# A change to a kernel

A Trainium2 kernel in Tile. Each change is traced through the code before it is run; then its result is given, and at the end why.

## The kernel

This version passes the check below.

~~~python
from contextlib import ExitStack
import concourse.bass as bass
import concourse.tile as tile
from concourse import mybir
from concourse.bass import ds
from concourse.bass_isa import ReduceOp
from concourse.masks import make_identity
from concourse._compat import with_exitstack
F32 = mybir.dt.float32
F16 = mybir.dt.float16
BF16 = mybir.dt.bfloat16
I32 = mybir.dt.int32
U16 = mybir.dt.uint16
U32 = mybir.dt.uint32
AF = mybir.ActivationFunctionType
ALU = mybir.AluOpType
AX = mybir.AxisListType
PSUM = bass.MemoryType.PSUM
BIG = 1.0e30
SLOPE = 0.2
EPS = 1.0e-5
@with_exitstack
def gnn_ffn_kernel(
    ctx: ExitStack,
    tc: tile.TileContext,
    x: bass.AP,
    src: bass.AP,
    dst: bass.AP,
    gW1: bass.AP,
    ga_src1: bass.AP,
    ga_dst1: bass.AP,
    gb1: bass.AP,
    gW2: bass.AP,
    ga_src2: bass.AP,
    ga_dst2: bass.AP,
    gb2: bass.AP,
    Wqkv: bass.AP,
    Wproj: bass.AP,
    Wrouter: bass.AP,
    W1: bass.AP,
    W2: bass.AP,
    ln1_g: bass.AP,
    ln1_b: bass.AP,
    ln2_g: bass.AP,
    ln2_b: bass.AP,
    out: bass.AP,
):
    nc = tc.nc
    N, D = x.shape
    E = src.shape[0]
    P = 128
    T = 125
    NT = N // T
    DC = D // P
    DH = D // 2
    H, HD = 12, 64
    NE = Wrouter.shape[1]
    FF = W1.shape[2]
    FC = FF // P
    SUB = 8
    GE = SUB * P
    NG = -(-E // GE)
    assert NT * T == N and DC * P == D and FC * P == FF and DH <= 512
    BANKS = [(c, min(512, N - c)) for c in range(0, N, 512)]
    NCK = len(BANKS)
    CW = -(-N // NCK)
    CHUNKS = [(c, min(CW, N - c)) for c in range(0, N, CW)]
    const = ctx.enter_context(tc.tile_pool(name="const", bufs=1))
    big = ctx.enter_context(tc.tile_pool(name="big", bufs=1))
    wpool = ctx.enter_context(tc.tile_pool(name="w", bufs=1))
    small = ctx.enter_context(tc.tile_pool(name="small", bufs=3))
    ident = const.tile([P, P], F32, name="ident")
    make_identity(nc, ident)
    eps = const.tile([P, 1], F32, name="eps")
    nc.vector.memset(eps, EPS)
    iota8 = const.tile([T, NE], F32, name="iota8")
    nc.gpsimd.iota(iota8, pattern=[[1, NE]], base=0, channel_multiplier=0,
                   allow_small_or_imprecise_dtypes=True)
    def load_big_weight(w, name):
        t = wpool.tile([P, DC, D], F32, tag="w", name=name)
        nc.sync.dma_start(t, w.rearrange("(c p) f -> p c f", p=P))
        return t
    def ln_stats(row):
        st = small.tile([T, 2, 6], F32, tag="st", name="st")
        for s in range(2):
            nc.vector.bn_stats(st[:, s, :], row[:, s * DH:(s + 1) * DH])
        mv = small.tile([T, 2], F32, tag="mv", name="mv")
        nc.vector.bn_aggr(mv, st.rearrange("p a b -> p (a b)"))
        sd = small.tile([T, 1], F32, tag="sd", name="sd")
        nc.scalar.activation(sd, mv[:, 1:2], AF.Sqrt, bias=eps[:T])
        rstd = small.tile([T, 1], F32, tag="rstd", name="rstd")
        nc.vector.reciprocal(rstd, sd)
        return mv[:, 0:1], rstd
    def ln_apply(o, row, mean, rstd):
        nc.vector.tensor_scalar(o, row, mean, rstd, ALU.subtract, ALU.mult)
    def transpose_rows(psum, row, evict):
        for c0 in range(0, DC, 3):
            pt = psum.tile([P, 4, P], F32, tag="tr", name="ptr")
            for c in range(c0, c0 + 3):
                nc.tensor.transpose(pt[:, c - c0, :T], row[:, c * P:(c + 1) * P], ident[:T, :T])
            evict(c0, 3, pt)
    xs = big.tile([T, NT, D], F32, tag="X", name="xs")
    with tc.tile_pool(name="cnt", bufs=1) as cpool:
        cnt = cpool.tile([T, NT, N], U16, name="cnt")
        with tc.tile_pool(name="edge", bufs=1) as ep, \
                tc.tile_pool(name="onehot", bufs=2) as op, \
                tc.tile_pool(name="eps1", bufs=1, space=PSUM) as eps1, \
                tc.tile_pool(name="eps2", bufs=2, space=PSUM) as eps2:
            rows = {}
            for name, e, pad, eng in (("d", dst, N - 1, nc.sync), ("s", src, -1, nc.scalar)):
                ri = ep.tile([NG, GE], I32, name=f"ri_{name}")
                nc.vector.memset(ri, pad)
                full = E // GE
                eng.dma_start(ri[:full], e[0:full * GE].rearrange("(g e) -> g e", e=GE))
                if full < NG:
                    eng.dma_start(ri[full:NG, 0:E - full * GE],
                                  e[full * GE:E].rearrange("(g e) -> g e", g=1))
                rf = ep.tile([NG, GE], F32, name=f"rf_{name}")
                nc.vector.tensor_copy(rf, ri)
                rows[name] = rf
            for t in range(NT):
                eng = nc.sync if t % 2 == 0 else nc.scalar
                eng.dma_start(xs[:, t, :], x[t * T:(t + 1) * T, :])
            gw = load_big_weight(gW1, "gw1")
            iota = ep.tile([P, N], F16, name="iota")
            nc.gpsimd.iota(iota, pattern=[[1, N]], base=0, channel_multiplier=0,
                           allow_small_or_imprecise_dtypes=True)
            mx = ep.tile([NG, 2], F32, name="mx")
            nc.vector.tensor_reduce(mx[:, 0:1], rows["d"], AX.X, ALU.max)
            nc.vector.tensor_reduce(mx[:, 1:2], rows["d"], AX.X, ALU.min)
            first = ep.tile([NG, NT], F32, name="first")
            nc.gpsimd.iota(first, pattern=[[T, NT]], base=0, channel_multiplier=0,
                           allow_small_or_imprecise_dtypes=True)
            gup = ep.tile([NG, 1], F32, name="gup")
            nc.gpsimd.iota(gup, pattern=[[0, 1]], base=1, channel_multiplier=1,
                           allow_small_or_imprecise_dtypes=True)
            gdn = ep.tile([NG, 1], F32, name="gdn")
            nc.gpsimd.iota(gdn, pattern=[[0, 1]], base=NG, channel_multiplier=-1,
                           allow_small_or_imprecise_dtypes=True)
            ta = ep.tile([NG, NT], F32, name="ta")
            nc.vector.tensor_scalar(ta, first, mx[:, 0:1], None, ALU.is_le)
            tb = ep.tile([NG, NT], F32, name="tb")
            nc.vector.tensor_scalar(tb, first, float(T), mx[:, 1:2], ALU.add, ALU.is_gt)
            nc.vector.tensor_mul(ta, ta, tb)
            span = ep.tile([P, 2, NT], F32, name="span")
            nc.vector.memset(span, 0.0)
            nc.vector.tensor_scalar(span[:NG, 0, :], ta, gdn, None, ALU.mult)
            nc.vector.tensor_scalar(span[:NG, 1, :], ta, gup, None, ALU.mult)
            spanr = ep.tile([P, 2, NT], F32, name="spanr")
            nc.gpsimd.partition_all_reduce(
                spanr.rearrange("p a b -> p (a b)"), span.rearrange("p a b -> p (a b)"), P, ReduceOp.max)
            nc.vector.tensor_scalar(spanr[0:1, 0, :], spanr[0:1, 0, :], -1.0, float(NG), ALU.mult, ALU.add)
            nc.vector.tensor_tensor(spanr[0:1, 0, :], spanr[0:1, 0, :], spanr[0:1, 1, :], ALU.min)
            spani = ep.tile([1, 2, NT], I32, name="spani")
            nc.vector.tensor_copy(spani, spanr[0:1])
            col = {}
            for name in ("d", "s"):
                pe = eps1.tile([P, SUB, NG], F32, tag="pe", name=f"pe_{name}")
                for k in range(SUB):
                    nc.tensor.transpose(pe[:, k, :], rows[name][:, k * P:(k + 1) * P], ident[:NG, :NG])
                ct = ep.tile([P, SUB, NG], F32, name=f"col_{name}")
                nc.vector.tensor_copy(ct, pe)
                col[name] = ct
            nc.vector.memset(cnt, 0)
            for t in range(NT):
                lo = nc.values_load(spani[0:1, 0, t:t + 1], min_val=0, max_val=NG - 1)
                hi = nc.values_load(spani[0:1, 1, t:t + 1], min_val=0, max_val=NG)
                with tc.For_i(lo, hi, 1) as g:
                    ohd = op.tile([P, SUB, T], BF16, tag="ohd", name="ohd")
                    ohs = op.tile([P, SUB, N], BF16, tag="ohs", name="ohs")
                    for k in range(SUB):
                        nc.vector.tensor_scalar(ohd[:, k, :], iota[:, t * T:(t + 1) * T],
                                                col["d"][:, k, ds(g, 1)], None, ALU.is_equal)
                        nc.vector.tensor_scalar(ohs[:, k, :], iota,
                                                col["s"][:, k, ds(g, 1)], None, ALU.is_equal)
                    pc = eps2.tile([T, NCK * 512], F32, tag="pc", name="pc")
                    for k in range(SUB):
                        for c, w in BANKS:
                            nc.tensor.matmul(pc[:, c:c + w], ohd[:, k, :], ohs[:, k, c:c + w],
                                             start=(k == 0), stop=(k == SUB - 1))
                    nc.vector.tensor_tensor(cnt[:, t, :], cnt[:, t, :], pc[:, :N], ALU.add)
            for t in range(NT):
                d = cnt[:, t, t * T:(t + 1) * T]
                nc.vector.tensor_tensor(d, d, ident[:T, :T], ALU.add)
        with tc.tile_pool(name="gwork", bufs=2) as gp, \
                tc.tile_pool(name="gvec", bufs=1) as gv, \
                tc.tile_pool(name="gpo", bufs=2, space=PSUM) as gpo, \
                tc.tile_pool(name="gpt", bufs=3, space=PSUM) as gpt:
            def evict_to(xT, t, func=None):
                def evict(c0, n, pt):
                    o = xT[:, c0:c0 + n, t * T:(t + 1) * T]
                    if func is not None:
                        nc.scalar.activation(o, pt[:, :n, :T], func)
                    elif c0 == 0:
                        nc.scalar.copy(o, pt[:, :n, :T])
                    else:
                        nc.vector.tensor_copy(o, pt[:, :n, :T])
                return evict
            xT = big.tile([P, DC, N], F32, tag="A", name="xnT")
            for t in range(NT):
                mean, rstd = ln_stats(xs[:, t, :])
                xn = gp.tile([T, D], F32, tag="row", name="xn")
                ln_apply(xn, xs[:, t, :], mean, rstd)
                transpose_rows(gpt, xn, evict_to(xT, t))
            def gat_layer(layer, xT, w, a_src, a_dst, b):
                vec = gv.tile([T, 3, D], F32, tag="vec", name=f"vec{layer}")
                for i, a in enumerate((a_src, a_dst, b)):
                    nc.scalar.dma_start(vec[:, i, :], bass.AP(tensor=a.tensor, offset=a.offset,
                                                              ap=[[0, T], [1, D]]))
                h = big.tile([T, NT, D], F32, tag="B", name=f"h{layer}")
                es = gv.tile([T, 2, NT], F32, tag="es", name=f"es{layer}")
                for t in range(NT):
                    po = gpo.tile([T, 2, 512], F32, tag="po", name="ph")
                    for s in range(2):
                        for c in range(DC):
                            nc.tensor.matmul(po[:, s, :DH], xT[:, c, t * T:(t + 1) * T],
                                             w[:, c, s * DH:(s + 1) * DH],
                                             start=(c == 0), stop=(c == DC - 1))
                    nc.scalar.copy(h[:, t, :].rearrange("p (s d) -> p s d", s=2), po[:, :, :DH])
                    for i in range(2):
                        scr = gp.tile([T, D], F32, tag="row", name="scr")
                        nc.vector.scalar_tensor_tensor(scr, h[:, t, :], 1.0, vec[:, i, :],
                                                       op0=ALU.mult, op1=ALU.mult,
                                                       accum_out=es[:, i, t:t + 1])
                esb = gv.tile([T, N], F32, tag="esb", name=f"esb{layer}")
                for t0 in range(0, NT, 4):
                    n = min(4, NT - t0)
                    pt = gpt.tile([P, 4, P], F32, tag="tr", name="pes")
                    for t in range(t0, t0 + n):
                        nc.tensor.transpose(pt[:T, t - t0, :T],
                                            es[:, 0, t:t + 1].to_broadcast([T, T]), ident[:T, :T])
                    nc.scalar.copy(esb[:, t0 * T:(t0 + n) * T].rearrange("p (a b) -> p a b", b=T),
                                   pt[:T, :n, :T])
                for t in range(NT):
                    ed = es[:, 1, t:t + 1]
                    e = gp.tile([T, N], F32, tag="e", name="e", bufs=3)
                    nc.vector.tensor_scalar(e, cnt[:, t, :], 0.0, -BIG, ALU.is_equal, ALU.mult)
                    mx = small.tile([T, 1], F32, tag="mx", name="mx")
                    nc.vector.tensor_tensor_reduce(out=e, in0=e, in1=esb, scale=1.0, scalar=-3.0e38,
                                                   op0=ALU.add, op1=ALU.max, accum_out=mx)
                    nm = small.tile([T, 1], F32, tag="nm", name="nm")
                    nc.vector.tensor_scalar(nm, mx, ed, -1.0, ALU.add, ALU.mult)
                    nc.vector.scalar_tensor_tensor(nm, nm, SLOPE, nm, op0=ALU.mult, op1=ALU.min)
                    nc.scalar.activation(e, e, AF.Identity, bias=ed)
                    nc.vector.scalar_tensor_tensor(e, e, SLOPE, e, op0=ALU.mult, op1=ALU.max)
                    nc.scalar.activation(e, e, AF.Exp, bias=nm)
                    z = small.tile([T, 1], F32, tag="z", name="z")
                    nc.vector.scalar_tensor_tensor(e, e, 1.0, cnt[:, t, :], op0=ALU.mult,
                                                   op1=ALU.mult, accum_out=z)
                    rz = small.tile([T, 1], F32, tag="rz", name="rz")
                    nc.vector.reciprocal(rz, z)
                    wT = gp.tile([T, NT, T], F32, tag="wT", name="wT")
                    for j0 in range(0, NT, 4):
                        n = min(4, NT - j0)
                        pt = gpt.tile([P, 4, P], F32, tag="tr", name="pw")
                        for j in range(j0, j0 + n):
                            nc.tensor.transpose(pt[:T, j - j0, :T], e[:, j * T:(j + 1) * T],
                                                ident[:T, :T])
                        if j0 == 4:
                            nc.vector.tensor_copy(wT[:, j0:j0 + n, :], pt[:T, :n, :T])
                        else:
                            nc.scalar.copy(wT[:, j0:j0 + n, :], pt[:T, :n, :T])
                    po = gpo.tile([T, 2, 512], F32, tag="po", name="pagg")
                    for s in range(2):
                        for j in range(NT):
                            nc.tensor.matmul(po[:, s, :DH], wT[:, j, :], h[:, j, s * DH:(s + 1) * DH],
                                             start=(j == 0), stop=(j == NT - 1))
                    o = gp.tile([T, D], F32, tag="row", name="o")
                    nc.vector.scalar_tensor_tensor(
                        o.rearrange("p (s d) -> p s d", s=2), po[:, :, :DH], rz,
                        vec[:, 2, :].rearrange("p (s d) -> p s d", s=2), op0=ALU.mult, op1=ALU.add)
                    yield t, o
            x1T = None
            for t, o in gat_layer(1, xT, gw, ga_src1, ga_dst1, gb1):
                if t == 0:
                    x1T = big.tile([P, DC, N], F32, tag="A", name="x1T")
                    gw = load_big_weight(gW2, "gw2")
                transpose_rows(gpt, o, evict_to(x1T, t, AF.Relu))
            for t, o in gat_layer(2, x1T, gw, ga_src2, ga_dst2, gb2):
                nc.vector.tensor_add(xs[:, t, :], xs[:, t, :], o)
    lnp = const.tile([P, 4, DC], F32, name="lnp")
    for i, a in enumerate((ln1_g, ln1_b, ln2_g, ln2_b)):
        nc.scalar.dma_start(lnp[:, i, :], a.rearrange("(c p) -> p c", p=P))
    wr = const.tile([P, DC, NE], F32, name="wr")
    nc.scalar.dma_start(wr, Wrouter.rearrange("(c p) e -> p c e", p=P))
    st0 = const.tile([T, 2, NT], F32, name="st0")
    with tc.tile_pool(name="att", bufs=2) as ap, \
            tc.tile_pool(name="att1", bufs=1) as ap1, \
            tc.tile_pool(name="aps", bufs=2, space=PSUM) as aps, \
            tc.tile_pool(name="apt", bufs=2, space=PSUM) as apt:
        def affine(xT, t, i):
            def evict(c0, n, pt):
                for c in range(c0, c0 + n):
                    nc.scalar.activation(xT[:, c, t * T:(t + 1) * T], pt[:, c - c0, :T], AF.Identity,
                                         scale=lnp[:, i, c:c + 1], bias=lnp[:, i + 1, c:c + 1])
            return evict
        wv = wpool.tile([P, DC, D], F32, tag="w", name="wv")
        nc.sync.dma_start(wv, Wqkv[:, 2 * D:3 * D].rearrange("(c p) f -> p c f", p=P))
        yT = big.tile([P, DC, N], F32, tag="A", name="yT")
        for t in range(NT):
            mean, rstd = ln_stats(xs[:, t, :])
            nc.vector.tensor_copy(st0[:, 0, t:t + 1], mean)
            nc.vector.tensor_copy(st0[:, 1, t:t + 1], rstd)
            y = ap.tile([T, D], F32, tag="row", name="y")
            ln_apply(y, xs[:, t, :], mean, rstd)
            mean, rstd = ln_stats(y)
            ln_apply(y, y, mean, rstd)
            transpose_rows(apt, y, affine(yT, t, 0))
        v = big.tile([T, NT, D], F32, tag="B", name="v")
        for t in range(NT):
            for s in range(2):
                pv = apt.tile([P, 512], F32, tag="tr", name="pv")
                for c in range(DC):
                    nc.tensor.matmul(pv[:T, :DH], yT[:, c, t * T:(t + 1) * T],
                                     wv[:, c, s * DH:(s + 1) * DH],
                                     start=(c == 0), stop=(c == DC - 1))
                if s == 0:
                    nc.scalar.copy(v[:, t, s * DH:(s + 1) * DH], pv[:T, :DH])
                else:
                    nc.vector.tensor_copy(v[:, t, s * DH:(s + 1) * DH], pv[:T, :DH])
        wp = load_big_weight(Wproj, "wp")
        aT = ap1.tile([P, DC, N], F32, name="aT")
        QG = 2
        for p in range(DC):
            wqk = ap.tile([P, DC, 2, P], F32, tag="wqk", name="wqk")
            for i in range(2):
                nc.sync.dma_start(wqk[:, :, i, :], Wqkv[:, i * D + p * P:i * D + (p + 1) * P].rearrange(
                    "(c p) f -> p c f", p=P))
            qk = ap.tile([P, 2, N], F32, tag="qk", name="qk")
            for i in range(2):
                for c0, w in CHUNKS:
                    pq = apt.tile([P, 512], F32, tag="tr", name="pq")
                    for c in range(DC):
                        nc.tensor.matmul(pq[:, :w], wqk[:, c, i, :], yT[:, c, c0:c0 + w],
                                         start=(c == 0), stop=(c == DC - 1))
                    if i == 0:
                        nc.scalar.mul(qk[:, i, c0:c0 + w], pq[:, :w], HD ** -0.5)
                    else:
                        nc.vector.tensor_copy(qk[:, i, c0:c0 + w], pq[:, :w])
            for q0 in range(0, NT, QG):
                pTs = []
                for hh in range(2):
                    r = hh * HD
                    pT = ap.tile([T, NT, QG * T], F32, tag="pT", name="pT")
                    pTs.append(pT)
                    for qi in range(QG):
                        q = q0 + qi
                        ps = aps.tile([T, NCK * 512], F32, tag="ps", name="ps")
                        for c0, w in BANKS:
                            nc.tensor.matmul(ps[:, c0:c0 + w], qk[r:r + HD, 0, q * T:(q + 1) * T],
                                             qk[r:r + HD, 1, c0:c0 + w], start=True, stop=True)
                        nm = small.tile([T, 1], F32, tag="nm", name="anm")
                        nc.vector.tensor_reduce(nm, ps[:, :N], AX.X, ALU.max, negate=True)
                        e = ap.tile([T, N], F32, tag="e", name="ae")
                        z = small.tile([T, 1], F32, tag="z", name="az")
                        nc.scalar.activation(e, ps[:, :N], AF.Exp, bias=nm, accum_out=z)
                        rz = small.tile([T, 1], F32, tag="rz", name="arz")
                        nc.vector.reciprocal(rz, z)
                        nc.vector.tensor_scalar(e, e, rz, None, ALU.mult)
                        for j0 in range(0, NT, 4):
                            n = min(4, NT - j0)
                            pt = apt.tile([P, 4, P], F32, tag="tr", name="pp")
                            for j in range(j0, j0 + n):
                                nc.tensor.transpose(pt[:T, j - j0, :T], e[:, j * T:(j + 1) * T],
                                                    ident[:T, :T])
                            o = pT[:, j0:j0 + n, qi * T:(qi + 1) * T]
                            if j0 == 4:
                                nc.vector.tensor_copy(o, pt[:T, :n, :T])
                            else:
                                nc.scalar.copy(o, pt[:T, :n, :T])
                pav = apt.tile([P, 512], F32, tag="tr", name="pav")
                for hh in range(2):
                    hd0 = (2 * p + hh) * HD
                    for j in range(NT):
                        nc.tensor.matmul(pav[hh * HD:(hh + 1) * HD, :QG * T], v[:, j, hd0:hd0 + HD],
                                         pTs[hh][:, j, :], start=(j == 0), stop=(j == NT - 1))
                nc.vector.tensor_copy(aT[:, p, q0 * T:(q0 + QG) * T], pav[:, :QG * T])
        y2 = big.tile([T, NT, D], F32, tag="A", name="y2")
        fT = big.tile([P, DC, N], F32, tag="B", name="fT")
        top = const.tile([T, NT, 8], F32, name="top")
        at = const.tile([T, NT, 8], U32, name="at")
        for t in range(NT):
            ln_apply(y2[:, t, :], xs[:, t, :], st0[:, 0, t:t + 1], st0[:, 1, t:t + 1])
            for s in range(2):
                po = apt.tile([P, 512], F32, tag="tr", name="po")
                for c in range(DC):
                    nc.tensor.matmul(po[:T, :DH], aT[:, c, t * T:(t + 1) * T],
                                     wp[:, c, s * DH:(s + 1) * DH],
                                     start=(c == 0), stop=(c == DC - 1))
                o = y2[:, t, s * DH:(s + 1) * DH]
                nc.vector.tensor_add(o, o, po[:T, :DH])
            mean, rstd = ln_stats(y2[:, t, :])
            yn = ap.tile([T, D], F32, tag="row", name="yn")
            ln_apply(yn, y2[:, t, :], mean, rstd)
            transpose_rows(apt, yn, affine(fT, t, 2))
            pl = apt.tile([P, 512], F32, tag="tr", name="pl")
            for c in range(DC):
                nc.tensor.matmul(pl[:T, :NE], fT[:, c, t * T:(t + 1) * T], wr[:, c, :],
                                 start=(c == 0), stop=(c == DC - 1))
            lg = small.tile([T, NE], F32, tag="lg", name="lg")
            nc.vector.tensor_copy(lg, pl[:T, :NE])
            nc.vector.max(top[:, t, :], lg)
            nc.vector.max_index(at[:, t, :], top[:, t, :], lg)
    with tc.tile_pool(name="moe", bufs=2) as mp, \
            tc.tile_pool(name="gate", bufs=1) as gate, \
            tc.tile_pool(name="mph", bufs=4, space=PSUM) as mph, \
            tc.tile_pool(name="mpo", bufs=2, space=PSUM) as mpo:
        we = gate.tile([T, NT, NE], F32, name="we")
        pr = gate.tile([T, 2, NT], F32, name="pr")
        atf = gate.tile([T, 2, NT], F32, name="atf")
        for i in range(2):
            nc.vector.tensor_copy(atf[:, i, :], at[:, :, i])
        nc.vector.tensor_sub(pr[:, 1, :], top[:, :, 1], top[:, :, 0])
        nc.scalar.activation(pr[:, 1, :], pr[:, 1, :], AF.Exp)
        nc.vector.tensor_scalar_add(pr[:, 0, :], pr[:, 1, :], 1.0)
        nc.vector.reciprocal(pr[:, 0, :], pr[:, 0, :])
        nc.vector.tensor_mul(pr[:, 1, :], pr[:, 1, :], pr[:, 0, :])
        oh = gate.tile([T, 2, NT, NE], F32, name="oh")
        for i in range(2):
            nc.vector.tensor_tensor(oh[:, i], iota8[:, None, :].to_broadcast([T, NT, NE]),
                                    atf[:, i, :, None].to_broadcast([T, NT, NE]), ALU.is_equal)
            nc.vector.tensor_tensor(oh[:, i], oh[:, i],
                                    pr[:, i, :, None].to_broadcast([T, NT, NE]), ALU.mult)
        nc.vector.tensor_add(we, oh[:, 0], oh[:, 1])
        for e in range(NE):
            w1 = mp.tile([P, DC, FF], F32, tag="w1", name="w1")
            nc.sync.dma_start(w1, W1[e].rearrange("(c p) f -> p c f", p=P))
            w2 = mp.tile([P, FC, D], F32, tag="w2", name="w2")
            nc.sync.dma_start(w2, W2[e].rearrange("(c p) f -> p c f", p=P))
            hT = mp.tile([P, FC, N], F32, tag="hT", name="hT")
            for f in range(FC):
                for c0, w in CHUNKS:
                    ph = mph.tile([P, 512], F32, tag="ph", name="phe")
                    for c in range(DC):
                        nc.tensor.matmul(ph[:, :w], w1[:, c, f * P:(f + 1) * P], fT[:, c, c0:c0 + w],
                                         start=(c == 0), stop=(c == DC - 1))
                    nc.scalar.activation(hT[:, f, c0:c0 + w], ph[:, :w], AF.Gelu)
            for t in range(NT):
                po = mpo.tile([T, 2, 512], F32, tag="po", name="poe")
                for s in range(2):
                    for f in range(FC):
                        nc.tensor.matmul(po[:, s, :DH], hT[:, f, t * T:(t + 1) * T],
                                         w2[:, f, s * DH:(s + 1) * DH],
                                         start=(f == 0), stop=(f == FC - 1))
                acc = y2[:, t, :].rearrange("p (s d) -> p s d", s=2)
                nc.vector.scalar_tensor_tensor(acc, po[:, :, :DH], we[:, t, e:e + 1], acc,
                                               op0=ALU.mult, op1=ALU.add)
                if e == NE - 1:
                    nc.vector.tensor_add(y2[:, t, :], y2[:, t, :], xs[:, t, :])
                    nc.sync.dma_start(out[t * T:(t + 1) * T, :], y2[:, t, :])
_INS = ['x', 'src', 'dst', 'L0_gnn_W1', 'L0_gnn_att_src1', 'L0_gnn_att_dst1', 'L0_gnn_b1',
        'L0_gnn_W2', 'L0_gnn_att_src2', 'L0_gnn_att_dst2', 'L0_gnn_b2', 'L0_ffn_Wqkv',
        'L0_ffn_Wproj', 'L0_ffn_Wrouter', 'L0_ffn_W1', 'L0_ffn_W2', 'L0_ffn_ln1_g',
        'L0_ffn_ln1_b', 'L0_ffn_ln2_g', 'L0_ffn_ln2_b']
_OUTS = [((1250, 768), 'float32')]
def kernel(**inputs):
    import numpy as _np
    import concourse.bacc as _bacc
    import concourse.tile as _tile
    from concourse import mybir as _mybir
    from concourse.bass_utils import run_bass_kernel_spmd as _run
    nc = _bacc.Bacc("TRN2", target_bir_lowering=False, num_devices=1)
    arrays, args = {}, []
    for name in _INS:
        a = _np.ascontiguousarray(inputs[name])
        arrays[f"in_{name}_dram"] = a
        args.append(nc.dram_tensor(f"in_{name}_dram", a.shape, _mybir.dt.from_np(a.dtype), kind="ExternalInput").ap())
    for i, (shape, dtype) in enumerate(_OUTS):
        dt = _mybir.dt.from_np(_np.dtype(dtype))
        args.append(nc.dram_tensor(f"out_{i}_dram", shape, dt, kind="ExternalOutput").ap())
    with _tile.TileContext(nc) as tc:
        gnn_ffn_kernel(tc, *args)
    r = _run(nc, [arrays], core_ids=[0])
    got = tuple(r.results[0][f"out_{i}_dram"] for i in range(len(_OUTS)))
    return got[0]
~~~

## The check

Each version is built for the chip and then run in the instruction-level simulator with its race detector on. The run must end, and the outputs must be finite and agree with the reference within bounds. A version can fail by a data race, a semaphore race, a deadlock, NaN or inf, wrong values, a read of memory that it has not written, or a refusal by the build. The simulator fills memory that was never written with NaN and refuses most reads of bytes that still belong to an earlier tile. Tile gives a tile its slot at its first write; tiles of one tag take their slots in the order in which the code first writes them, while other ready work may be reordered; a deadlock over slots is found when the kernel is built.

## Change 1, to the kernel above

~~~diff
--- before.py
+++ after.py
@@ -61,14 +61,22 @@
     GE = SUB * P
     NG = -(-E // GE)
     assert NT * T == N and DC * P == D and FC * P == FF and DH <= 512
+    CAP = 512
+    REG = 10 * P
+    assert REG >= N and CAP % P == 0
     BANKS = [(c, min(512, N - c)) for c in range(0, N, 512)]
     NCK = len(BANKS)
     CW = -(-N // NCK)
     CHUNKS = [(c, min(CW, N - c)) for c in range(0, N, CW)]
     const = ctx.enter_context(tc.tile_pool(name="const", bufs=1))
     big = ctx.enter_context(tc.tile_pool(name="big", bufs=1))
-    wpool = ctx.enter_context(tc.tile_pool(name="w", bufs=1))
     small = ctx.enter_context(tc.tile_pool(name="small", bufs=3))
+    dram = ctx.enter_context(tc.tile_pool(name="dram", bufs=1, space=bass.MemoryType.DRAM))
+    xd = dram.tile([NE * REG, D], F32, name="xd")
+    od = dram.tile([NE * REG, D], F32, name="od")
+    early = ctx.enter_context(ExitStack())
+    ab = early.enter_context(tc.tile_pool(name="ab", bufs=1))
+    wpool = early.enter_context(tc.tile_pool(name="w", bufs=1))
     ident = const.tile([P, P], F32, name="ident")
     make_identity(nc, ident)
     eps = const.tile([P, 1], F32, name="eps")
@@ -196,7 +204,7 @@
                     else:
                         nc.vector.tensor_copy(o, pt[:, :n, :T])
                 return evict
-            xT = big.tile([P, DC, N], F32, tag="A", name="xnT")
+            xT = ab.tile([P, DC, N], F32, tag="A", name="xnT")
             for t in range(NT):
                 mean, rstd = ln_stats(xs[:, t, :])
                 xn = gp.tile([T, D], F32, tag="row", name="xn")
@@ -207,7 +215,7 @@
                 for i, a in enumerate((a_src, a_dst, b)):
                     nc.scalar.dma_start(vec[:, i, :], bass.AP(tensor=a.tensor, offset=a.offset,
                                                               ap=[[0, T], [1, D]]))
-                h = big.tile([T, NT, D], F32, tag="B", name=f"h{layer}")
+                h = ab.tile([T, NT, D], F32, tag="B", name=f"h{layer}")
                 es = gv.tile([T, 2, NT], F32, tag="es", name=f"es{layer}")
                 for t in range(NT):
                     po = gpo.tile([T, 2, 512], F32, tag="po", name="ph")
@@ -273,7 +281,7 @@
             x1T = None
             for t, o in gat_layer(1, xT, gw, ga_src1, ga_dst1, gb1):
                 if t == 0:
-                    x1T = big.tile([P, DC, N], F32, tag="A", name="x1T")
+                    x1T = ab.tile([P, DC, N], F32, tag="A", name="x1T")
                     gw = load_big_weight(gW2, "gw2")
                 transpose_rows(gpt, o, evict_to(x1T, t, AF.Relu))
             for t, o in gat_layer(2, x1T, gw, ga_src2, ga_dst2, gb2):
@@ -284,6 +292,9 @@
     wr = const.tile([P, DC, NE], F32, name="wr")
     nc.scalar.dma_start(wr, Wrouter.rearrange("(c p) e -> p c e", p=P))
     st0 = const.tile([T, 2, NT], F32, name="st0")
+    top = const.tile([T, NT, 8], F32, name="top")
+    slot = const.tile([T, NT, 2], I32, name="slot")
+    more = const.tile([1, 1], I32, name="more")
     with tc.tile_pool(name="att", bufs=2) as ap, \
             tc.tile_pool(name="att1", bufs=1) as ap1, \
             tc.tile_pool(name="aps", bufs=2, space=PSUM) as aps, \
@@ -296,7 +307,7 @@
             return evict
         wv = wpool.tile([P, DC, D], F32, tag="w", name="wv")
         nc.sync.dma_start(wv, Wqkv[:, 2 * D:3 * D].rearrange("(c p) f -> p c f", p=P))
-        yT = big.tile([P, DC, N], F32, tag="A", name="yT")
+        yT = ab.tile([P, DC, N], F32, tag="A", name="yT")
         for t in range(NT):
             mean, rstd = ln_stats(xs[:, t, :])
             nc.vector.tensor_copy(st0[:, 0, t:t + 1], mean)
@@ -306,7 +317,7 @@
             mean, rstd = ln_stats(y)
             ln_apply(y, y, mean, rstd)
             transpose_rows(apt, y, affine(yT, t, 0))
-        v = big.tile([T, NT, D], F32, tag="B", name="v")
+        v = ab.tile([T, NT, D], F32, tag="B", name="v")
         for t in range(NT):
             for s in range(2):
                 pv = apt.tile([P, 512], F32, tag="tr", name="pv")
@@ -375,79 +386,168 @@
                         nc.tensor.matmul(pav[hh * HD:(hh + 1) * HD, :QG * T], v[:, j, hd0:hd0 + HD],
                                          pTs[hh][:, j, :], start=(j == 0), stop=(j == NT - 1))
                 nc.vector.tensor_copy(aT[:, p, q0 * T:(q0 + QG) * T], pav[:, :QG * T])
-        y2 = big.tile([T, NT, D], F32, tag="A", name="y2")
-        fT = big.tile([P, DC, N], F32, tag="B", name="fT")
-        top = const.tile([T, NT, 8], F32, name="top")
-        at = const.tile([T, NT, 8], U32, name="at")
+        mats = ap.tile([T, 2, T], F32, tag="e", name="mats")
+        ones, before = mats[:, 0, :], mats[:, 1, :]
+        nc.vector.memset(ones, 1.0)
+        nc.gpsimd.iota(before, pattern=[[1, T]], base=0, channel_multiplier=-1,
+                       allow_small_or_imprecise_dtypes=True)
+        nc.vector.tensor_scalar(before, before, 0.0, None, ALU.is_gt)
+        y2s = ab.tile([T, NT, D], F32, tag="A", name="y2s")
+        fTs = ab.tile([P, DC, N], F32, tag="B", name="fTs")
         for t in range(NT):
-            ln_apply(y2[:, t, :], xs[:, t, :], st0[:, 0, t:t + 1], st0[:, 1, t:t + 1])
+            y2 = y2s[:, t, :]
+            fT = fTs[:, :, t * T:(t + 1) * T]
+            ln_apply(y2, xs[:, t, :], st0[:, 0, t:t + 1], st0[:, 1, t:t + 1])
             for s in range(2):
                 po = apt.tile([P, 512], F32, tag="tr", name="po")
                 for c in range(DC):
                     nc.tensor.matmul(po[:T, :DH], aT[:, c, t * T:(t + 1) * T],
                                      wp[:, c, s * DH:(s + 1) * DH],
                                      start=(c == 0), stop=(c == DC - 1))
-                o = y2[:, t, s * DH:(s + 1) * DH]
+                o = y2[:, s * DH:(s + 1) * DH]
                 nc.vector.tensor_add(o, o, po[:T, :DH])
-            mean, rstd = ln_stats(y2[:, t, :])
+            mean, rstd = ln_stats(y2)
             yn = ap.tile([T, D], F32, tag="row", name="yn")
-            ln_apply(yn, y2[:, t, :], mean, rstd)
-            transpose_rows(apt, yn, affine(fT, t, 2))
+            ln_apply(yn, y2, mean, rstd)
+            nc.vector.tensor_add(xs[:, t, :], xs[:, t, :], y2)
+            transpose_rows(apt, yn, affine(fTs, t, 2))
             pl = apt.tile([P, 512], F32, tag="tr", name="pl")
             for c in range(DC):
-                nc.tensor.matmul(pl[:T, :NE], fT[:, c, t * T:(t + 1) * T], wr[:, c, :],
+                nc.tensor.matmul(pl[:T, :NE], fT[:, c, :], wr[:, c, :],
                                  start=(c == 0), stop=(c == DC - 1))
             lg = small.tile([T, NE], F32, tag="lg", name="lg")
             nc.vector.tensor_copy(lg, pl[:T, :NE])
             nc.vector.max(top[:, t, :], lg)
-            nc.vector.max_index(at[:, t, :], top[:, t, :], lg)
-    with tc.tile_pool(name="moe", bufs=2) as mp, \
+            at = small.tile([T, 8], U32, tag="at", name="at")
+            nc.vector.max_index(at, top[:, t, :], lg)
+            atf = small.tile([T, 2], F32, tag="atf", name="atf")
+            nc.vector.tensor_copy(atf, at[:, 0:2])
+            oh = small.tile([T, 2, NE], F32, tag="oh", name="oh")
+            for i in range(2):
+                nc.vector.tensor_scalar(oh[:, i, :], iota8, atf[:, i:i + 1], None, ALU.is_equal)
+            both = small.tile([T, NE], F32, tag="both", name="both")
+            nc.vector.tensor_add(both, oh[:, 0, :], oh[:, 1, :])
+            pr = apt.tile([P, 512], F32, tag="tr", name="prk")
+            nc.tensor.matmul(pr[:T, :NE], before, both, start=True, stop=(t == 0))
+            if t > 0:
+                nc.tensor.matmul(pr[:T, :NE], ones, seen, start=False, stop=True)
+            new = small.tile([T, NE], F32, tag="seen", name="seen")
+            if t == 0:
+                nc.vector.tensor_copy(new, both)
+            else:
+                nc.vector.tensor_add(new, seen, both)
+            seen = new
+            rank = small.tile([T, 2], F32, tag="rank", name="rank")
+            for i in range(2):
+                nc.vector.scalar_tensor_tensor(oh[:, i, :], oh[:, i, :], 1.0, pr[:T, :NE],
+                                               op0=ALU.mult, op1=ALU.mult, accum_out=rank[:, i:i + 1])
+            nc.vector.scalar_tensor_tensor(rank, atf, float(REG), rank, op0=ALU.mult, op1=ALU.add)
+            nc.vector.tensor_copy(slot[:, t, :], rank)
+            for i in range(2):
+                nc.gpsimd.indirect_dma_start(
+                    out=xd, out_offset=bass.IndirectOffsetOnAxis(ap=slot[:, t, i:i + 1], axis=0),
+                    in_=yn, in_offset=None)
+        pn = apt.tile([P, 512], F32, tag="tr", name="pn")
+        nc.tensor.matmul(pn[:T, :NE], ones, seen, start=True, stop=True)
+        most = small.tile([T, 1], F32, tag="most", name="most")
+        nc.vector.tensor_reduce(most, pn[:T, :NE], AX.X, ALU.max)
+        nc.vector.tensor_scalar(most, most, float(CAP), float(NE), ALU.is_gt, ALU.mult)
+        nc.vector.tensor_copy(more, most[0:1])
+    early.close()
+    with tc.tile_pool(name="moe", bufs=2, reuse_waits="tile") as mp, \
             tc.tile_pool(name="gate", bufs=1) as gate, \
-            tc.tile_pool(name="mph", bufs=4, space=PSUM) as mph, \
+            tc.tile_pool(name="mpt", bufs=2, space=PSUM) as mpt, \
+            tc.tile_pool(name="mph", bufs=2, space=PSUM) as mph, \
             tc.tile_pool(name="mpo", bufs=2, space=PSUM) as mpo:
-        we = gate.tile([T, NT, NE], F32, name="we")
         pr = gate.tile([T, 2, NT], F32, name="pr")
-        atf = gate.tile([T, 2, NT], F32, name="atf")
-        for i in range(2):
-            nc.vector.tensor_copy(atf[:, i, :], at[:, :, i])
         nc.vector.tensor_sub(pr[:, 1, :], top[:, :, 1], top[:, :, 0])
         nc.scalar.activation(pr[:, 1, :], pr[:, 1, :], AF.Exp)
         nc.vector.tensor_scalar_add(pr[:, 0, :], pr[:, 1, :], 1.0)
         nc.vector.reciprocal(pr[:, 0, :], pr[:, 0, :])
         nc.vector.tensor_mul(pr[:, 1, :], pr[:, 1, :], pr[:, 0, :])
-        oh = gate.tile([T, 2, NT, NE], F32, name="oh")
-        for i in range(2):
-            nc.vector.tensor_tensor(oh[:, i], iota8[:, None, :].to_broadcast([T, NT, NE]),
-                                    atf[:, i, :, None].to_broadcast([T, NT, NE]), ALU.is_equal)
-            nc.vector.tensor_tensor(oh[:, i], oh[:, i],
-                                    pr[:, i, :, None].to_broadcast([T, NT, NE]), ALU.mult)
-        nc.vector.tensor_add(we, oh[:, 0], oh[:, 1])
+        def load(w1s, w2s, rows, n):
+            w1 = mp.tile([P, DC, FF], F32, tag="w1", name="w1")
+            nc.sync.dma_start(w1, w1s)
+            w2 = mp.tile([P, FC, D], F32, tag="w2", name="w2")
+            nc.sync.dma_start(w2, w2s)
+            return w1, w2
+        def fetch(rows, n):
+            xr = mp.tile([P, CAP // P, D], F32, tag="xr", name="xr")
+            nc.sync.dma_start(xr[:, :n, :], rows.rearrange("(s p) d -> p s d", p=P))
+            return xr
+        def turn(xr, n):
+            xT = mp.tile([P, DC, CAP], F32, tag="xT", name="xT")
+            for c in range(DC):
+                pt = mpt.tile([P, 512], F32, tag="pt", name="pt")
+                for s in range(n):
+                    nc.tensor.transpose(pt[:, s * P:(s + 1) * P], xr[:, s, c * P:(c + 1) * P], ident)
+                if c % 2 == 0:
+                    nc.scalar.activation(xT[:, c, :n * P], pt[:, :n * P], AF.Identity,
+                                         scale=lnp[:, 2, c:c + 1], bias=lnp[:, 3, c:c + 1])
+                else:
+                    nc.vector.tensor_scalar(xT[:, c, :n * P], pt[:, :n * P], lnp[:, 2, c:c + 1],
+                                            lnp[:, 3, c:c + 1], ALU.mult, ALU.add)
+            return xT
+        def first(w1, xT, n):
+            hT = mp.tile([P, FC, CAP], F32, tag="hT", name="hT")
+            for f in range(FC):
+                ph = mph.tile([P, 512], F32, tag="ph", name="phe")
+                for c in range(DC):
+                    nc.tensor.matmul(ph[:, :n * P], w1[:, c, f * P:(f + 1) * P], xT[:, c, :n * P],
+                                     start=(c == 0), stop=(c == DC - 1))
+                nc.scalar.activation(hT[:, f, :n * P], ph[:, :n * P], AF.Gelu)
+            return hT
+        def second(w2, hT, n, rows):
+            ot = mp.tile([P, CAP // P, D], F32, tag="ot", name="ot")
+            for s in range(n):
+                po = mpo.tile([P, 2, 512], F32, tag="po", name="poe")
+                for d in range(2):
+                    for f in range(FC):
+                        nc.tensor.matmul(po[:, d, :DH], hT[:, f, s * P:(s + 1) * P],
+                                         w2[:, f, d * DH:(d + 1) * DH],
+                                         start=(f == 0), stop=(f == FC - 1))
+                o = ot[:, s, :].rearrange("p (s d) -> p s d", s=2)
+                if s % 2 == 0:
+                    nc.vector.tensor_copy(o, po[:, :, :DH])
+                else:
+                    nc.scalar.copy(o, po[:, :, :DH])
+            nc.scalar.dma_start(rows.rearrange("(s p) d -> p s d", p=P), ot[:, :n, :])
+        NS = CAP // P
+        def weights(e):
+            return load(W1[e].rearrange("(c p) f -> p c f", p=P), W2[e].rearrange("(c p) f -> p c f", p=P),
+                        None, None)
+        w = weights(0)
+        xr = fetch(xd[0:CAP, :], NS)
+        xT = turn(xr, NS)
         for e in range(NE):
+            w1, w2 = w
+            hT = first(w1, xT, NS)
+            if e + 1 < NE:
+                w = weights(e + 1)
+                xr = fetch(xd[(e + 1) * REG:(e + 1) * REG + CAP, :], NS)
+                xT = turn(xr, NS)
+            second(w2, hT, NS, od[e * REG:e * REG + CAP, :])
+        over = nc.values_load(more[0:1, 0:1], min_val=0, max_val=NE)
+        with tc.For_i(0, over, 1) as e:
             w1 = mp.tile([P, DC, FF], F32, tag="w1", name="w1")
-            nc.sync.dma_start(w1, W1[e].rearrange("(c p) f -> p c f", p=P))
+            nc.sync.dma_start(w1, W1[ds(e, 1)].rearrange("o (c p) f -> p (o c) f", p=P))
             w2 = mp.tile([P, FC, D], F32, tag="w2", name="w2")
-            nc.sync.dma_start(w2, W2[e].rearrange("(c p) f -> p c f", p=P))
-            hT = mp.tile([P, FC, N], F32, tag="hT", name="hT")
-            for f in range(FC):
-                for c0, w in CHUNKS:
-                    ph = mph.tile([P, 512], F32, tag="ph", name="phe")
-                    for c in range(DC):
-                        nc.tensor.matmul(ph[:, :w], w1[:, c, f * P:(f + 1) * P], fT[:, c, c0:c0 + w],
-                                         start=(c == 0), stop=(c == DC - 1))
-                    nc.scalar.activation(hT[:, f, c0:c0 + w], ph[:, :w], AF.Gelu)
-            for t in range(NT):
-                po = mpo.tile([T, 2, 512], F32, tag="po", name="poe")
-                for s in range(2):
-                    for f in range(FC):
-                        nc.tensor.matmul(po[:, s, :DH], hT[:, f, t * T:(t + 1) * T],
-                                         w2[:, f, s * DH:(s + 1) * DH],
-                                         start=(f == 0), stop=(f == FC - 1))
-                acc = y2[:, t, :].rearrange("p (s d) -> p s d", s=2)
-                nc.vector.scalar_tensor_tensor(acc, po[:, :, :DH], we[:, t, e:e + 1], acc,
+            nc.sync.dma_start(w2, W2[ds(e, 1)].rearrange("o (c p) f -> p (o c) f", p=P))
+            for r0 in range(CAP, REG, CAP):
+                n = min(NS, (REG - r0) // P)
+                xr = fetch(xd[ds(e * REG + r0, n * P), :], n)
+                xT = turn(xr, n)
+                hT = first(w1, xT, n)
+                second(w2, hT, n, od[ds(e * REG + r0, n * P), :])
+        for t in range(NT):
+            for i in range(2):
+                r = mp.tile([T, D], F32, tag="back", name="back", bufs=4)
+                nc.gpsimd.indirect_dma_start(
+                    out=r, out_offset=None, in_=od,
+                    in_offset=bass.IndirectOffsetOnAxis(ap=slot[:, t, i:i + 1], axis=0))
+                nc.vector.scalar_tensor_tensor(xs[:, t, :], r, pr[:, i, t:t + 1], xs[:, t, :],
                                                op0=ALU.mult, op1=ALU.add)
-                if e == NE - 1:
-                    nc.vector.tensor_add(y2[:, t, :], y2[:, t, :], xs[:, t, :])
-                    nc.sync.dma_start(out[t * T:(t + 1) * T, :], y2[:, t, :])
+            nc.sync.dma_start(out[t * T:(t + 1) * T, :], xs[:, t, :])
 _INS = ['x', 'src', 'dst', 'L0_gnn_W1', 'L0_gnn_att_src1', 'L0_gnn_att_dst1', 'L0_gnn_b1',
         'L0_gnn_W2', 'L0_gnn_att_src2', 'L0_gnn_att_dst2', 'L0_gnn_b2', 'L0_ffn_Wqkv',
         'L0_ffn_Wproj', 'L0_ffn_Wrouter', 'L0_ffn_W1', 'L0_ffn_W2', 'L0_ffn_ln1_g',
~~~

### Trace

1. The diff, hunk by hunk.
- Setup: `CAP = 512`, `REG = 1280`; DRAM tiles `xd` and `od`, each [NE*1280, 768]; pools `ab` and `w` move under an ExitStack `early`.
- GNN: tags A and B now come from `ab`.
- Before attention: `top`, `slot` (I32) and `more` in `const`; `at` leaves `const`.
- Attention: `yT` and `v` come from `ab`.
- Router: `mats` under tag "e"; `y2s`, `fTs`; residual added into `xs`; ranks through PSUM tag "tr"; two scatters per t into `xd`; the overflow flag.
- MoE: pools `moe`, `gate`, `mpt`, `mph`, `mpo`; static blocks of 512 rows per expert; `For_i(0, over)` for rows 512 to 1279; two gathers per t from `od`; output from `xs`.

2. Does SBUF still fit in the attention phase? Per partition: `xs` 30720, A 30720, B 30720, w 18432, together 110592. Pool `att`: row 6144, wqk 12288, qk 20000, pT 20000, e 10000, together 68432; `aT` 30000. The sum is 209024. With tiles padded to 32 bytes these large tiles gain about 128. New `const`: 512+32+32+96+192+96+320+96+32 = 1408. New `small`, three slots of (64 + 9 tiles of 32 as before, less lg counted once): the old tags st, mv, sd, rstd, mx, nm, z, rz, lg make 320 and the new tags at, atf, oh, both, seen, rank, most make 256, so 3*576 = 1728. Total 212288 against about 208 KiB, about 212800. It fits by about 500 bytes.

3. Is the MoE phase within space? FF is not printed. The old phase held 110592 plus 2*(w1 + w2 + hT), where each 128 of FF costs 3072 + 3072 + 5000 bytes per slot. The old fit therefore bounds FF at 512. At 512 the new phase needs w1 and w2 49152, xr 24576, xT 24576, hT 16384, ot 24576, back 12288, xs 30720, together 182272. It fits, since `early.close()` precedes it. PSUM: 2 + 2 + 2*2 = 8 banks. In attention, aps takes 2*3 and apt 2, also 8.

4. Are ranks right? `before` is iota m - k, then `is_gt` 0, so before[k, m] is 1 for m > k. The matmul gives each token m the number of earlier tokens in its tile. At t = 0, `stop=(t == 0)` closes the group. At t = 1 `ones` against `seen` adds tile 0's counts; at t = 9 it adds those of tiles 0 to 8. The group's first matmul has start=True and both target the same columns of one bank, as the Trainium skill's PSUM page requires. The rank is at most 1249, below 1280. Slot = expert*1280 + rank, exact in fp32. Slots are distinct for distinct (token, expert) pairs.

5. Does `seen` survive? At t the tile is written from the t-1 tile; three slots cover the two live ones. `mats` takes a slot of tag "e" after the last attention `e`, and no later "e" tile is written, so `ones` and `before` stay until `pn`.

6. Are PSUM operands legal? `scalar_tensor_tensor` reads `oh` from SBUF and `pr` from PSUM: one PSUM tensor input on VectorE, permitted. GpSimd writes only SBUF with iota and issues the scatters from `yn` in SBUF. `slot` is written by VectorE before each scatter and Tile orders the pair.

7. Is the residual kept? `yn` is formed from `y2` before `xs += y2`, and nothing later needs the old `xs[:, t]`. The affine of ln2 is applied in `turn` with `lnp[:, 2]` and `lnp[:, 3]`, matching `affine(fTs, t, 2)` for the router.

8. Slots of `moe`: trip e = 0 runs `first`, then loads weights(1), fetches and turns block 1, then `second`. At e = 1 weights(2) needs the slot of weights(0), last read by `second` of e = 0, already issued. Two slots suffice and no cycle forms. At e = NE-1 no prefetch is made. `reuse_waits="tile"` is an option whose meaning is not printed; nothing is rested on it.

9. Who writes the rows that `fetch` reads? Each trip reads `xd[e * REG:e * REG + CAP, :]`, 512 rows. The only writers of `xd` are the scatters `out=xd`, 125 rows each, 10*2 times: 2500 rows. `nc.vector.max` writes eight values from `lg` and `iota8` is [T, NE], which makes NE at least 8. The static fetches cover at least 8*512 = 4096 rows. With NE = 8 the mean load is 312, so rows about 312 to 511 of an average region have no writer. No memset or DMA clears `xd` first. Whatever the routing, at least 1596 fetched rows were never written.

10. What happens to those rows? They hold NaN by the simulator's fill. `nc.sync.dma_start(xr[:, :n, :], ...)` brings them into `xr`; row 312 sits in s = 2, partition 56. `nc.tensor.transpose(pt[:, s * P:(s + 1) * P], ...)` carries them into `pt`, the Identity activation writes NaN into `xT`, then the matmuls and Gelu give NaN in `hT`, `ot` and `od`.

11. Could the NaN stay harmless? In the two matmuls a token is a column of `xT` and then an output partition, so bad tokens stay in their own rows of `od`, and the gather takes only ranks that exist. The transpose is the doubtful spot: as a true product with the identity, NaN*0 would spoil real tokens 256 to 311 of the same block. Even as pure data movement, NaN is still produced by activation and matmul on the way, which the check counts.

12. Overflow loop: `more` is 0 or NE. (o c) merges because D = DC*P. r0 = 512 gives n = 4, r0 = 1024 gives n = 2. If entered it also reads unwritten rows. The final gathers follow all `od` writes through Tile's tracking, and each gathered row was written by a block that covers its rank.

13. Weighing. Space, banks, ranks and slots hold. The fault of steps 9 and 10 is certain on every schedule: the padding rows of `xd` have no writer, and the first expert whose load is below 512 brings NaN into compute. The root is an unwritten read, but it shows itself as NaN, since the simulator fills such bytes with NaN. The forecast is NaN on the way, with the unwritten-read class as the near alternative.

Verdict before the run: it produces NaN or inf (chance of passing: 14 in 100).

### Result

The version produced NaN or inf.

~~~text
NonfiniteError: xd_66 has 109824 nan elements, 27.9296875%
~~~

## Trying a fix

Steps 9 and 10 found this fault. The message counts 109824 of 393216 elements of `xd_66`: 143 of the 512 rows in one static `fetch`, so 369 were scattered. Every row of `xd` needs a finite value before the scatters, since the overflow loop also reads rows 512 to 1279.

~~~diff
--- before.py
+++ after.py
@@ -131,4 +131,8 @@
                 eng.dma_start(xs[:, t, :], x[t * T:(t + 1) * T, :])
             gw = load_big_weight(gW1, "gw1")
+            zero = ab.tile([P, REG // P, D], F32, tag="A", name="zero")
+            nc.vector.memset(zero, 0.0)
+            for r in range(0, NE * REG, REG):
+                nc.sync.dma_start(xd[r:r + REG, :].rearrange("(s p) d -> p s d", p=P), zero)
             iota = ep.tile([P, N], F16, name="iota")
             nc.gpsimd.iota(iota, pattern=[[1, N]], base=0, channel_multiplier=0,
~~~

The NE copies cover every row of `xd`, and the scatters overwrite the occupied ones after them through Tile's tracking. Padding rows become finite throughout the expert. `zero` takes 10*768*4 = 30720 bytes, the size tag A already has for `y2s`, and is released once its DMAs finish, before `xnT`. The remaining risk is the gather from `od`: rows past CAP stay unwritten, and a check over the whole source instead of the indexed rows would report them. Chance of passing: 77 in 100.

The patched version passed the check.

The run confirms that finite values in every row of `xd` before the scatters remove the NaN; the patched version was not run on a chip. The patch cures the fault and keeps the fixed blocks. It also zeroes rows that the scatters overwrite, and `xnT` must wait for the DMAs that read `zero`, both being of tag A. The gather from `od` passed. The forecast's "rows past CAP stay unwritten" holds only if the overflow loop is not entered, because that loop writes rows 512 to 1279 of every region of `od`. The result does not show which case ran, so it does not show that a gather over partly unwritten `od` is accepted.

## Why change 1 failed

The deciding rule is the check's own: memory that was never written holds NaN, so a fixed-size read needs a writer for every row in it. Before the change the experts read `fT`, whose N columns the router had all written, and no block was wider than the tokens it held.

On a chip, finite leftovers would stay in padding tokens, which nothing gathers. Leftover NaN patterns could reach real tokens only through the transpose, and whether they spread there is not settled by this run. Harm is unclear, not run.

The trace in hindsight. Steps 9 and 10 decided it. The slice that step 9 quotes for the read is the one that `second` uses on `od`; trip e fetches `xd[(e + 1) * REG:(e + 1) * REG + CAP, :]`, and block 0 is fetched before the loop, so the 512 rows per expert stand. Step 12's "(o c) merges because D = DC*P" names a condition that the merge does not need: `ds(e, 1)` leaves o with size 1, so (o c) has only the entries of c, for W1 and W2 alike. Step 9's NE of at least 8, and so its 1596 rows, is inferred from `nc.vector.max`; NE is not printed. The figure of 312 was a mean; the reported block had more rows written than that. The message names the DRAM tile, so the run stopped on its data; the later path through compute in steps 10 and 11 was not reached, and the transpose doubt stays open. The passing result settles the space, bank and slot doubts for the build and simulator only. The unwritten overflow rows of step 12 are zeroed in the patched version, though the result does not show whether the overflow loop was entered.

To carry over. When a dense loop is replaced by scatter into fixed-capacity regions, compare the rows each block fetches with the rows the scatters fill, and find who initialises the difference. For a gather, check that every row an index can select has a writer.
